# A change to a kernel

A Trainium2 kernel in Tile for eight cores. Each change is traced through the code before it is run; then its result is given, and at the end why.

## The reference

~~~python
import numpy as np
import jax
import jax.numpy as jnp
def _softmax(x, axis=-1):
    return jax.nn.softmax(x, axis=axis)
def _gelu(x):
    return jax.nn.gelu(x, approximate=True)
def _silu(x):
    return jax.nn.silu(x)
def _sigmoid(x):
    return jax.nn.sigmoid(x)
def _layernorm(x, axis=-1, eps=1e-05):
    m = jnp.mean(x, axis=axis, keepdims=True)
    v = jnp.var(x, axis=axis, keepdims=True)
    return (x - m) / jnp.sqrt(v + eps)
def _scatter_add(tgt, idx, src, axis=0):
    return tgt.at[idx].add(src)
def _segment_sum(src, seg, n):
    return jax.ops.segment_sum(src, seg, n)
kernel_name = 'mk_flamingo_gated_d1_seqx_r4_0bcec6'
def setup_float32(seed: int=0):
    np.random.seed(seed)
    _w = jnp.asarray
    def _rec_inputs():
        import jax
        import jax.numpy as jnp
        _rk = jax.random.key(0)
        x = -0.000125 + 0.9999 * jax.random.normal(jax.random.fold_in(_rk, 1), (2, 512, 1024), jnp.float32)
        _lenS = 512 - jax.random.randint(jax.random.fold_in(_rk, 7), (2,), 0, max(1, 512 // 4) + 1, jnp.int32)
        _lenS2 = 1024 - jax.random.randint(jax.random.fold_in(_rk, 8), (2,), 0, max(1, 1024 // 4) + 1, jnp.int32)
        _ctx_4096P = jax.random.normal(jax.random.fold_in(_rk, 11), (2, 16, 1024), jnp.float32)
        _ctx_4096c = jax.random.dirichlet(jax.random.fold_in(_rk, 511), 0.3 * jnp.ones((16,), jnp.float32), (2, 1024))
        _ctx_4096t = jnp.einsum('bsk,bkd->bsd', _ctx_4096c, _ctx_4096P)
        _ctx_4096t = _ctx_4096t * jax.lax.rsqrt(jnp.mean(jnp.square(_ctx_4096t)) + 1e-12) * 0.953939
        ctx_4096 = -5.72187e-05 + 0.999849 * (_ctx_4096t + 0.3 * jax.random.normal(jax.random.fold_in(_rk, 611), (2, 1024, 1024), jnp.float32))
        _g = jax.random.normal(jax.random.fold_in(_rk, 9001), (2, 1), jnp.float32)
        _g = jnp.sign(_g) * jnp.maximum(jnp.abs(_g), 1.0) + (_g == 0) * 1.0
        g_xattn = _g[0]
        g_ffn = _g[1]
        return (x, ctx_4096, g_xattn, g_ffn)
    x, ctx_4096, g_xattn, g_ffn = _rec_inputs()
    def _L0_xattn_setup():
        import jax, jax.numpy as jnp
        import numpy as np
        QMIN = 0.0
        QMAX = 255.0
        def fake_quant(x, scale, zp):
            s = scale.reshape(())
            z = zp.reshape(())
            q = jnp.clip(jnp.round(x / s + z), QMIN, QMAX)
            return (q - z) * s
        key = jax.random.key(0)
        k1, k2 = jax.random.split(key)
        B, M, K, N = (4, 512, 1024, 1024)
        x1 = jax.random.normal(k1, (B, M, K), dtype=jnp.float32)
        x2 = jax.random.normal(k2, (B, K, N), dtype=jnp.float32)
        x1_scale = jnp.full((1,), 8.0 / 255.0, dtype=jnp.float32)
        x1_zp = jnp.full((1,), 128.0, dtype=jnp.float32)
        x2_scale = jnp.full((1,), 8.0 / 255.0, dtype=jnp.float32)
        x2_zp = jnp.full((1,), 128.0, dtype=jnp.float32)
        return {'x1': x1, 'x2': x2, 'x1_scale': x1_scale, 'x1_zp': x1_zp, 'x2_scale': x2_scale, 'x2_zp': x2_zp}
    _L0_xattn_all = _L0_xattn_setup()
    _L0_xattn_in = {k: v for k, v in _L0_xattn_all.items() if k in ('x1_scale', 'x1_zp', 'x2_scale', 'x2_zp')}
    del _L0_xattn_all
    def _L0_ffn_setup():
        import jax, jax.numpy as jnp
        import numpy as np
        B, S, D, O, E, R = (4, 512, 1024, 1024, 8, 16)
        SCALING = 32.0 / 16.0
        MAX_THRESHOLD = 0.125
        key = jax.random.key(0)
        ks = jax.random.split(key, 8)
        return {'x': jax.random.normal(ks[0], (B, S, D), jnp.float32), 'W_base': jax.random.normal(ks[1], (O, D), jnp.float32) * (1.0 / np.sqrt(D)), 'b_base': jax.random.normal(ks[2], (O,), jnp.float32) * 0.02, 'W_gate': jax.random.normal(ks[3], (E, D), jnp.float32) * (1.0 / np.sqrt(D)), 'W_thr': jax.random.normal(ks[4], (D,), jnp.float32) * (1.0 / np.sqrt(D)), 'b_thr': jax.random.normal(ks[5], (1,), jnp.float32) * 0.02, 'A_w': jax.random.normal(ks[6], (E, R, D), jnp.float32) * (1.0 / np.sqrt(D)), 'B_w': jax.random.normal(ks[7], (E, O, R), jnp.float32) * (1.0 / np.sqrt(R))}
    _L0_ffn_all = _L0_ffn_setup()
    _L0_ffn_in = {k: v for k, v in _L0_ffn_all.items() if k in ('W_base', 'b_base', 'W_gate', 'W_thr', 'b_thr', 'A_w', 'B_w')}
    del _L0_ffn_all
    return {'x': x, 'ctx_4096': ctx_4096, 'g_xattn': g_xattn, 'g_ffn': g_ffn, 'L0_xattn_x1_scale': _L0_xattn_in['x1_scale'], 'L0_xattn_x1_zp': _L0_xattn_in['x1_zp'], 'L0_xattn_x2_scale': _L0_xattn_in['x2_scale'], 'L0_xattn_x2_zp': _L0_xattn_in['x2_zp'], 'L0_ffn_W_base': _L0_ffn_in['W_base'], 'L0_ffn_b_base': _L0_ffn_in['b_base'], 'L0_ffn_W_gate': _L0_ffn_in['W_gate'], 'L0_ffn_W_thr': _L0_ffn_in['W_thr'], 'L0_ffn_b_thr': _L0_ffn_in['b_thr'], 'L0_ffn_A_w': _L0_ffn_in['A_w'], 'L0_ffn_B_w': _L0_ffn_in['B_w']}
def reference_float32(x, ctx_4096, g_xattn, g_ffn, L0_xattn_x1_scale, L0_xattn_x1_zp, L0_xattn_x2_scale, L0_xattn_x2_zp, L0_ffn_W_base, L0_ffn_b_base, L0_ffn_W_gate, L0_ffn_W_thr, L0_ffn_b_thr, L0_ffn_A_w, L0_ffn_B_w):
    import jax
    import jax.numpy as jnp
    def _L0_xattn_ref(x1, x2, x1_scale, x1_zp, x2_scale, x2_zp):
        import jax, jax.numpy as jnp
        import numpy as np
        QMIN = 0.0
        QMAX = 255.0
        def fake_quant(x, scale, zp):
            s = scale.reshape(())
            z = zp.reshape(())
            q = jnp.clip(jnp.round(x / s + z), QMIN, QMAX)
            return (q - z) * s
        q1 = fake_quant(x1, x1_scale, x1_zp)
        q2 = fake_quant(x2, x2_scale, x2_zp)
        return jnp.matmul(q1, q2)
    def _L0_ffn_ref(x, W_base, b_base, W_gate, W_thr, b_thr, A_w, B_w):
        import jax, jax.numpy as jnp
        import numpy as np
        B, S, D, O, E, R = (4, 512, 1024, 1024, 8, 16)
        SCALING = 32.0 / 16.0
        MAX_THRESHOLD = 0.125
        base = jnp.einsum('bsd,od->bso', x, W_base) + b_base
        xf = x.reshape(-1, D)
        gate = jax.nn.softmax(xf @ W_gate.T, axis=-1)
        thr = jax.nn.sigmoid(xf @ W_thr + b_thr[0]) * MAX_THRESHOLD
        adapted = gate - thr[:, None]
        selected = (adapted >= 0).astype(x.dtype)
        w = adapted * selected
        wsum = jnp.sum(w, axis=-1, keepdims=True)
        wsum = jnp.where(wsum == 0, jnp.ones_like(wsum), wsum)
        w = w / wsum
        h = jnp.einsum('nd,erd->ner', xf, A_w)
        moe = jnp.einsum('ner,ne,eor->no', h, w, B_w) * SCALING
        return base + moe.reshape(base.shape)
    x = x + jnp.tanh(g_xattn[0]) * _L0_xattn_ref(_layernorm(x, axis=-1), ctx_4096, L0_xattn_x1_scale, L0_xattn_x1_zp, L0_xattn_x2_scale, L0_xattn_x2_zp)
    x = x + jnp.tanh(g_ffn[0]) * _L0_ffn_ref(_layernorm(x, axis=-1), L0_ffn_W_base, L0_ffn_b_base, L0_ffn_W_gate, L0_ffn_W_thr, L0_ffn_b_thr, L0_ffn_A_w, L0_ffn_B_w)
    return x
_drawn_inputs = setup_float32
def setup_float32(seed=0):
    import zlib
    import numpy as np
    out = dict(_drawn_inputs(seed))
    spreads = {}
    factors = {'L0_ffn_b_base': 62.626, 'L0_ffn_W_thr': 24.161}
    for name, (base, spread) in spreads.items():
        noise = np.random.default_rng([zlib.crc32(name.encode()), seed]).standard_normal(out[name].shape)
        drawn = base * np.exp(spread * noise) if base else spread * noise
        out[name] = jnp.asarray(drawn.astype(out[name].dtype))
    for name, factor in factors.items():
        out[name] = (out[name] * factor).astype(out[name].dtype)
    return out
def setup_inputs():
    return {k: jnp.asarray(v).astype(jnp.bfloat16) for k, v in setup_float32(0).items()}
def reference(**inputs):
    out = reference_float32(**{k: v.astype(jnp.float32) for k, v in inputs.items()})
    return jax.tree.map(lambda v: v.astype(jnp.bfloat16), out)
~~~

## The kernel

This version passes the check below.

~~~python
from contextlib import ExitStack
import concourse.bass as bass
import concourse.tile as tile
from concourse import mybir
from concourse.masks import make_identity
from concourse.libnrt import (PhysicalAddress, logical_to_physical_core_id, get_dma_mask_from_physical)
F32 = mybir.dt.float32
BF = mybir.dt.bfloat16
U8 = mybir.dt.uint8
ALU = mybir.AluOpType
ACT = mybir.ActivationFunctionType
AX = mybir.AxisListType
ENG = mybir.EngineType
POOL = ENG.Pool
def input_shard_spec():
    return {
        "x": ("core_a", ("core_b", "hbm"), None),
        "ctx_4096": ("core_a", None, "hbm"),
        "L0_ffn_W_base": (("hbm", "core_b"), None),
        "L0_ffn_b_base": ("hbm",),
        "L0_ffn_B_w": (None, "hbm", None),
    }
def peers(arm):
    base = arm.logical - arm.logical % 8
    return arm.logical % 8, [PhysicalAddress.from_phys(logical_to_physical_core_id(base + r, arm.node_id_4))
                             for r in range(8)]
def kernel(tc, ins, outs):
    nc = tc.nc
    V, S, G, T = nc.vector, nc.scalar, nc.gpsimd, nc.tensor
    x, ctx = ins["x"], ins["ctx_4096"]
    W, b = ins["L0_ffn_W_base"], ins["L0_ffn_b_base"]
    Wg, Wt = ins["L0_ffn_W_gate"], ins["L0_ffn_W_thr"]
    A, B = ins["L0_ffn_A_w"], ins["L0_ffn_B_w"]
    out = outs[0]
    D = 1024
    with (
        tc.tile_pool(name="sb", bufs=1) as sb,
        tc.tile_pool(name="ps", bufs=2, space=bass.MemoryType.PSUM) as ps,
        tc.tile_pool(name="pa", bufs=1, space=bass.MemoryType.PSUM) as pa,
    ):
        manual = ExitStack()
        manual.enter_context(tc.manual_schedule(engines={ENG.PE, ENG.DVE, ENG.Activation, ENG.Pool, ENG.SP}))
        def sbt(shape, name, dt=BF):
            return sb.tile(shape, dt, name=name)
        xt = sbt([128, D], "xt")
        scal = sbt([128, 7], "scal")
        ctxt = sbt([128, 8, 512], "ctxt")
        def ld_scal(q, i):
            n = ["L0_xattn_x2_scale", "L0_xattn_x2_zp", "L0_xattn_x1_scale", "L0_xattn_x1_zp",
                 "g_xattn", "g_ffn", "L0_ffn_b_thr"][i]
            q.dma_start(out=scal[:, i:i + 1], in_=ins[n][:].unsqueeze(0).to_broadcast([128, 1]))
        def ld_ctx(k):
            nc.sync.dma_start(out=ctxt[:, 2 * k:2 * k + 2, :],
                              in_=ctx[0, k * 256:(k + 1) * 256, :].rearrange("(c p) d -> p c d", p=128))
        for h in range(2):
            nc.sync.dma_start(out=xt[:, h * 512:(h + 1) * 512], in_=x[0, :, h * 512:(h + 1) * 512])
        ld_ctx(0)
        ld_scal(nc.sync, 2)
        ld_scal(nc.sync, 3)
        for k in range(1, 4):
            ld_ctx(k)
        half = sbt([128, 1], "half", F32)
        V.memset(half[:], -0.5)
        dummy = sbt([128, 1], "dummy", F32)
        S.activation(out=dummy[:], in_=half[:], func=ACT.Tanh)
        apid = nc.scalar.partition_id()
        At = sbt([128, D], "At")
        for h, off in enumerate([(apid % 2) * 512, 512 - (apid % 2) * 512]):
            nc.scalar.dma_start(out=At[:, h * 512:(h + 1) * 512],
                                in_=A[:, :, bass.ds(off, 512)].rearrange("e r d -> (e r) d"))
        pid = nc.sync.partition_id()
        offs = [(pid % 2) * 512, 512 - (pid % 2) * 512]
        Gt = sbt([9, D], "Gt")
        Wn = [sbt([128, 2, 512], f"Wn{h}") for h in range(2)]
        Bt = sbt([128, 8, 64], "Bt")
        row = sbt([2, 512], "row")
        def ld_w(h):
            nc.sync.dma_start(out=Wn[h][:], in_=W[:, bass.ds(offs[h], 512)].rearrange("(c p) d -> p c d", p=128))
        ld_w(0)
        for h in range(2):
            sl, src = slice(h * 512, (h + 1) * 512), bass.ds(offs[h], 512)
            nc.sync.dma_start(out=Gt[0:8, sl], in_=Wg[:, src])
            nc.sync.dma_start(out=Gt[8:9, sl], in_=Wt[src].unsqueeze(0))
        xo = [sbt([128, 512], f"xo{s}") for s in range(2)]
        q1T = [sbt([128, 8, 128], f"q1T{s}") for s in range(2)]
        x1 = [[sbt([128, 4, 128], f"x1_{s}{h}") for h in range(2)] for s in range(2)]
        ev = [[sbt([128, 8, 256], f"ev{s}{f}") for f in range(2)] for s in range(2)]
        WT = [[sbt([128, 4, 256], f"WT{f}{h}") for h in range(2)] for f in range(2)]
        wsb = [sbt([128, 2], f"wsb{f}") for f in range(2)]
        shared = [*WT[0], *WT[1], *wsb, xo[0], xo[1], q1T[1], x1[0][1], x1[1][1], *ev[0], *ev[1]]
        ones = sbt([128, 128], "ones")
        V.memset(ones[:], 1.0)
        zrow = sbt([128, 512], "zrow")
        V.memset(zrow[:], 0.0)
        floor = sbt([128, 9], "floor", F32)
        V.memset(floor[:], 0.0)
        V.memset(floor[:, 8:9], 1e-30)
        vv = [sbt([128, 18], f"vv{s}", F32) for s in range(2)]
        for v in vv:
            V.memset(v[:, 8:9], 0.0)
        AT = sbt([128, 8, 138], "AT")
        V.memset(AT[:, :, 137:138], 1.0 / D)
        onesD = sbt([128, 128], "onesD")
        V.memset(onesD[:], 1.0 / D)
        for i in (0, 1, 4):
            ld_scal(nc.gpsimd, i)
        ident = sbt([128, 128], "ident")
        make_identity(nc, ident[:])
        for i in (5, 6):
            ld_scal(nc.gpsimd, i)
        def bank(name):
            return pa.tile([128, 512], F32, name=name)
        def bank16(name, pool=pa):
            return pool.tile([128, 8, 128], BF, name=name)
        wb = bank("B1")
        def warm(n):
            for _ in range(n):
                T.matmul(wb[:], ones[:], zrow[:], start=True, stop=True)
        with tc.collective(replica_groups=[list(range(8))], shared_outs=[t[:] for t in shared], sems=16) as cc:
            sems = list(cc.sems)
            sx, sq, s10, s11, sw0, sw1, sws = sems[0:7]
            done, done_out = sems[7:9]
            def send(pp, me, dst, out_ap, in_ap, sem, local=None):
                cc.remote_dma(out_ap, in_ap, remote_sem=sem, pid=pp[dst].pnc, routing_id=pp[dst].rid,
                              local_sem=local or done,
                              dma_engine_mask=get_dma_mask_from_physical(pp[me].phys, pp[dst].phys))
            def swap(out_ap, in_ap, sem):
                for arm in tc.SwitchCoreId([POOL], n=512):
                    me, pp = peers(arm)
                    send(pp, me, me ^ 1, out_ap, in_ap, sem)
                cc.wait_inc(sem, 16, acquire=[out_ap])
            sc = sbt([128, 16], "sc", F32)
            u1 = sbt([128, D], "u1", U8)
            q1 = sbt([128, D], "q1")
            u2 = sbt([128, 8, 512], "u2", U8)
            q2 = sbt([128, 8, 512], "q2")
            st = sbt([128, 2, 6], "st", F32)
            mv = sbt([128, 8], "mv", F32)
            def p1(e, k, n=1):
                o, i = u2[:, k:k + n, :], ctxt[:, k:k + n, :]
                if e is S:
                    e.activation(out=o, in_=i, func=ACT.Identity, scale=sc[:, 7:8], bias=sc[:, 1:2])
                else:
                    e.tensor_scalar(out=o, in0=i, scalar1=sc[:, 7:8], scalar2=sc[:, 1:2], op0=ALU.mult, op1=ALU.add)
            def p2(e, k, n=1):
                o, i = q2[:, k:k + n, :], u2[:, k:k + n, :]
                if e is S:
                    e.activation(out=o, in_=i, func=ACT.Identity, bias=sc[:, 13:14])
                elif e is G:
                    e.tensor_scalar(out=o, in0=i, scalar1=1.0, scalar2=sc[:, 13:14], op0=ALU.mult, op1=ALU.add)
                else:
                    e.tensor_scalar(out=o, in0=i, scalar1=sc[:, 1:2], scalar2=None, op0=ALU.subtract)
            warm(15)
            for h in range(2):
                V.bn_stats(out=st[:, h, :], in_=xt[:, h * 512:(h + 1) * 512])
            V.bn_aggr(out=mv[:, 0:2], in_=st[:].rearrange("p a b -> p (a b)"))
            V.tensor_scalar_add(out=mv[:, 2:3], in0=mv[:, 1:2], scalar1=1e-5)
            G.tensor_tensor(out=mv[:, 3:4], in0=mv[:, 2:3], in1=half[:], op=ALU.pow)
            V.tensor_copy(out=sc[:, 0:2], in_=scal[:, 0:2])
            V.reciprocal(out=sc[:, 7:8], in_=sc[:, 0:1])
            V.tensor_copy(out=sc[:, 2:4], in_=scal[:, 2:4])
            V.tensor_scalar(out=sc[:, 13:14], in0=sc[:, 1:2], scalar1=-1.0, scalar2=None, op0=ALU.mult)
            V.reciprocal(out=sc[:, 4:5], in_=sc[:, 2:3])
            S.activation(out=sc[:, 9:10], in_=scal[:, 4:5], func=ACT.Tanh)
            p1(S, 0)
            p1(G, 1)
            p2(G, 1)
            V.tensor_tensor(out=mv[:, 4:5], in0=mv[:, 3:4], in1=sc[:, 4:5], op=ALU.mult)
            V.scalar_tensor_tensor(out=mv[:, 6:7], in0=mv[:, 0:1], scalar=mv[:, 4:5], in1=sc[:, 3:4],
                                   op0=ALU.mult, op1=ALU.subtract, reverse1=True)
            V.scalar_tensor_tensor(out=sc[:, 11:12], in0=sc[:, 2:3], scalar=sc[:, 0:1], in1=sc[:, 9:10],
                                   op0=ALU.mult, op1=ALU.mult)
            V.tensor_scalar(out=u1[:, 0:512], in0=xt[:, 0:512], scalar1=mv[:, 4:5], scalar2=mv[:, 6:7],
                            op0=ALU.mult, op1=ALU.add)
            S.activation(out=u1[:, 512:], in_=xt[:, 512:], func=ACT.Identity, scale=mv[:, 4:5], bias=mv[:, 6:7])
            p2(S, 0)
            for arm in tc.SwitchCoreId([POOL], n=512):
                me, pp = peers(arm)
                h = me % 2
                send(pp, me, me ^ 1, xo[1][:], xt[:, (1 - h) * 512:(2 - h) * 512], sx)
                send(pp, me, me, xo[0][:], xt[:, h * 512:(h + 1) * 512], sx)
            cc.wait_inc(sx, 32, acquire=[xo[0][:], xo[1][:]])
            p1(G, 2)
            p1(S, 4, 2)
            P = [[bank(f"{n}{i}") for i in range(2)] for n in "AB"]
            begun = {}
            def mm1(s, k, last=False):
                for m in range(4):
                    l = xo[s][:, m * 128:(m + 1) * 128] if k is None else q2[:, k, m * 128:(m + 1) * 128]
                    r = ident[:] if k is None else q1T[s][:, k, :]
                    T.matmul(P[s][m // 2][:, (m % 2) * 128:(m % 2 + 1) * 128], l, r, start=(s, m // 2) not in begun,
                             stop=last, skip_group_check=True)
                    begun[s, m // 2] = True
            def put_x1(s):
                own, sq_ = [t[:].rearrange("p a b -> p (a b)") for t in (x1[s][0], sqv[s][0])]
                V.tensor_copy(out=own[:, 0:256], in_=P[s][0][:, 0:256])
                S.activation(out=own[:, 256:], in_=P[s][1][:, 0:256], func=ACT.Copy)
                V.tensor_tensor(out=sq_[:, 0:256], in0=own[:, 0:256], in1=own[:, 0:256], op=ALU.mult)
                S.activation(out=sq_[:, 256:], in_=P[s][1][:, 0:256], func=ACT.Square)
            def tps(t, src, n):
                for j in range(8):
                    T.transpose(t[:, j, 0:n], src[:, j * 128:(j + 1) * 128], ident[0:n, 0:n])
            tq = []
            for h in range(2):
                sl = slice(h * 512, (h + 1) * 512)
                V.tensor_scalar(out=q1[:, sl], in0=u1[:, sl], scalar1=sc[:, 3:4], scalar2=sc[:, 11:12],
                                op0=ALU.subtract, op1=ALU.mult)
                t = bank16("tp", ps)
                tq.append(t)
                for j in range(4):
                    T.transpose(t[:, j, :], q1[:, (4 * h + j) * 128:(4 * h + j + 1) * 128], ident[:])
            tA = bank16("HG0")
            tps(tA, At, 128)
            for h in range(2):
                V.tensor_copy(out=q1T[0][:, 4 * h:4 * h + 4, :], in_=tq[h][:, 0:4, :])
            swap(q1T[1][:], q1T[0][:], sq)
            G.memset(Wn[1][0:1, 0, 0:1], 0.0)
            G.memset(Bt[0:1, 0, 0:1], 0.0)
            ld_w(1)
            nc.sync.dma_start(out=Bt[:], in_=B[:, :, :].rearrange("e (p c) r -> p e (c r)", c=4))
            nc.sync.dma_start(out=row[1:2, :], in_=b[:].unsqueeze(0))
            p1(S, 6)
            p2(S, 6)
            p1(G, 3)
            p2(G, 3)
            p2(V, 2)
            p1(V, 7)
            p2(V, 4)
            p2(V, 5)
            p2(V, 7)
            S.activation(out=AT[:, :, 0:128], in_=tA[:], func=ACT.Copy)
            WM = [sbt([128, 4, 256], f"WM{h}") for h in range(2)]
            wsp = [sbt([128, 2], f"wsp{h}", F32) for h in range(2)]
            wsm = sbt([128, 2], "wsm")
            junk = sbt([128, 512], "junk")
            def share(outs_, in_ap, sem):
                for arm in tc.SwitchCoreId([POOL], n=512):
                    me, pp = peers(arm)
                    o = outs_[(me // 2) % 2]
                    cc.remote_dma_fused([bass.RemoteDMATransfer(
                        dma_engine_mask=0xffff, srcs=[in_ap],
                        dsts=[bass.Dst(o, rid=pp[r].rid, pnc=pp[r].pnc, write_sem=sem.sem) for r in (me, me ^ 2)])],
                        local_sem=done)
                cc.wait_inc(sem, 32, acquire=list(outs_))
            def w_weights(h):
                w_transposes(h)
                share([WT[0][h][:], WT[1][h][:]], WM[h][:], [sw0, sw1][h])
            def w_transposes(h):
                t = ps.tile([128, 4, 2, 128], BF, name="tp")
                for kk in range(4):
                    for c in range(2):
                        T.transpose(t[:, kk, c, :], Wn[h][:, c, kk * 128:(kk + 1) * 128], ident[:])
                S.activation(out=WM[h][:].rearrange("p a b -> p (a b)"), in_=t[:].rearrange("p a b c -> p (a b c)"),
                             func=ACT.Copy)
            sqv = [[sbt([128, 4, 128], f"sqv{s}{h}") for h in range(2)] for s in range(2)]
            Bc = sbt([128, 4, 8, 16], "Bc")
            for k in (1, 0, 2, None):
                mm1(0, k)
            w_weights(0)
            for k in (4, 6, 5, 7):
                mm1(0, k)
            mm1(0, 3, last=True)
            tG = bank16("HG1")
            tps(tG, Gt, 9)
            put_x1(0)
            V.tensor_copy(out=AT[:, :, 128:136], in_=tG[:, :, 0:8])
            V.tensor_scalar(out=AT[:, :, 136:137], in0=tG[:, :, 8:9], scalar1=0.5, scalar2=None, op0=ALU.mult)
            swap(x1[1][1][:], x1[0][0][:], s11)
            ts1 = sbt([128, 4, 138], "ts1")
            ts2 = sbt([128, 2, 138], "ts2")
            G.tensor_copy(out=Bc[:], in_=Bt[:].rearrange("p e (c r) -> p c e r", c=4))
            G.tensor_tensor(out=ts1[:], in0=AT[:, 0:4, :], in1=AT[:, 4:8, :], op=ALU.add)
            G.tensor_tensor(out=ts2[:], in0=ts1[:, 0:2, :], in1=ts1[:, 2:4, :], op=ALU.add)
            for k in (None, 0, 1, 2, 3, 4, 5, 6):
                mm1(1, k)
            mm1(1, 7, last=True)
            S.activation(out=sc[:, 10:11], in_=scal[:, 5:6], func=ACT.Tanh)
            for c in range(2):
                S.activation(out=junk[:], in_=Wn[0][:, c, :], func=ACT.Copy, accum_out=wsp[0][:, c:c + 1])
            V.tensor_scalar(out=sc[:, 12:13], in0=scal[:, 6:7], scalar1=0.5, scalar2=None, op0=ALU.mult)
            V.reduce_sum(out=wsp[1][:], in_=Wn[1][:], axis=AX.X)
            V.tensor_add(out=wsm[:], in0=wsp[0][:], in1=wsp[1][:])
            V.tensor_tensor(out=sqv[1][1][:], in0=x1[1][1][:], in1=x1[1][1][:], op=ALU.mult)
            put_x1(1)
            swap(x1[0][1][:], x1[1][0][:], s10)
            share([wsb[0][:], wsb[1][:]], wsm[:], sws)
            HG = [None, None]
            def hg(s, h, first):
                if first:
                    HG[s] = bank(f"HG{s}")
                for k in range(4 * h, 4 * h + 4):
                    T.matmul(HG[s][:, 0:138], x1[s][h][:, k % 4, :], AT[:, k, :], start=(first and k % 4 == 0),
                             stop=(not first and k % 4 == 3), skip_group_check=True)
            def sumsq(s):
                for k in range(8):
                    T.matmul(HG[s][:, 138:139], sqv[s][k // 4][:, k % 4, :], onesD[:, 0:1], start=False,
                             stop=(k == 7), skip_group_check=True)
            Y = {}
            def yw(s, f, lo=0, hi=8):
                if lo == 0:
                    Y[s, f] = bank({(1, 0): "A0", (1, 1): "B0", (0, 0): "B1", (0, 1): "A1"}[s, f])
                for k in range(lo, hi):
                    T.matmul(Y[s, f][:, 0:256], x1[s][k // 4][:, k % 4, :], WT[f][k // 4][:, k % 4, :],
                             start=(k == 0), stop=False, skip_group_check=True)
            R = [sbt([128, 512], f"R{s}") for s in range(2)]
            def resid(s):
                t = bank16(["HG1", "A1"][s])
                for m in range(4):
                    T.transpose(t[:, m, :], x1[s][0][:, m, :], ident[:])
                return t[:, 0:4, :].rearrange("p m d -> p (m d)")
            gv = [sbt([128, 16], f"gv{s}", F32) for s in range(2)]
            diag = [sbt([128, 128], f"diag{s}") for s in range(2)]
            hc = [sbt([128, 138], f"hc{s}", F32) for s in range(2)]
            hw = [sbt([128, 128], f"hw{s}") for s in range(2)]
            hwT = [sbt([128, 128], f"hwT{s}") for s in range(2)]
            ms = [sbt([128, 2], f"ms{s}") for s in range(2)]
            msT = [sbt([2, 128], f"msT{s}") for s in range(2)]
            def stats(s):
                g, H = gv[s], HG[s]
                yield V.tensor_scalar(out=g[:, 0:1], in0=H[:, 137:138], scalar1=-1.0, scalar2=None, op0=ALU.mult)
                yield V.scalar_tensor_tensor(out=g[:, 2:3], in0=g[:, 0:1], scalar=g[:, 0:1], in1=H[:, 138:139],
                                             op0=ALU.mult, op1=ALU.subtract, reverse1=True)
                yield V.tensor_scalar(out=g[:, 2:3], in0=g[:, 2:3], scalar1=0.0, scalar2=1e-5, op0=ALU.max, op1=ALU.add)
                G.tensor_tensor(out=g[:, 3:4], in0=g[:, 2:3], in1=half[:], op=ALU.pow)
                yield V.scalar_tensor_tensor(out=hc[s][:], in0=sA[:], scalar=g[:, 0:1], in1=H[:, 0:138],
                                             op0=ALU.mult, op1=ALU.add)
                yield V.reduce_max(out=g[:, 4:5], in_=hc[s][:, 128:136], axis=AX.X)
                yield V.tensor_scalar(out=hc[s][:, 128:136], in0=hc[s][:, 128:136], scalar1=g[:, 4:5], scalar2=None,
                                      op0=ALU.subtract)
                yield V.tensor_copy(out=ms[s][:, 0:1], in_=g[:, 0:1])
            def gate(s):
                g, v = gv[s], vv[s]
                S.activation(out=g[:, 7:8], in_=hc[s][:, 136:137], func=ACT.Tanh, scale=g[:, 3:4], bias=sc[:, 12:13])
                S.activation(out=v[:, 0:8], in_=hc[s][:, 128:136], func=ACT.Exp, scale=g[:, 3:4],
                             accum_out=g[:, 6:7])
                yield V.tensor_tensor(out=ms[s][:, 1:2], in0=g[:, 2:3], in1=g[:, 3:4], op=ALU.mult)
                yield V.tensor_scalar(out=g[:, 7:8], in0=g[:, 7:8], scalar1=0.0625, scalar2=0.0625,
                                      op0=ALU.mult, op1=ALU.add)
                yield V.tensor_tensor(out=g[:, 7:8], in0=g[:, 7:8], in1=g[:, 6:7], op=ALU.mult)
                yield V.scalar_tensor_tensor(out=v[:, 9:18], in0=v[:, 0:9], scalar=g[:, 7:8], in1=floor[:],
                                             op0=ALU.subtract, op1=ALU.max, accum_out=g[:, 8:9])
                yield V.reciprocal(out=g[:, 9:10], in_=g[:, 8:9])
                yield V.tensor_tensor(out=hw[s][:].rearrange("p (e r) -> p e r", e=8),
                                      in0=hc[s][:, 0:128].rearrange("p (e r) -> p e r", e=8),
                                      in1=v[:, 9:17].unsqueeze(2).to_broadcast([128, 8, 16]), op=ALU.mult)
                yield V.tensor_scalar(out=diag[s][:], in0=ident[:], scalar1=g[:, 9:10], scalar2=None, op0=ALU.mult)
                yield V.tensor_tensor(out=g[:, 12:13], in0=sc[:, 10:11], in1=g[:, 3:4], op=ALU.mult)
            def take(gen, n):
                for _ in range(n):
                    next(gen, None)
            def run(*gens):
                gens = list(gens)
                while gens:
                    for one in list(gens):
                        if next(one, None) is None:
                            gens.remove(one)
            def ms_rows(s):
                t = bank16("tp", ps)
                T.transpose(t[0:2, 0, :], ms[s][:], ident[:])
                S.activation(out=msT[s][:], in_=t[0:2, 0, :], func=ACT.Copy)
            def hw_rows(s):
                t = ps.tile([128, 512], F32, name="tp")
                T.matmul(t[:, 0:128], hw[s][:], diag[s][:], start=True, stop=True)
                V.tensor_copy(out=hwT[s][:], in_=t[:, 0:128])
            BT = sbt([128, 128, 4], "BT")
            BTf = BT[:].rearrange("p o c -> p (o c)")
            def means(s, f):
                sl = slice(f * 256, (f + 1) * 256)
                T.matmul(Y[s, f][:, 0:256], msT[s][:], row[:, sl], start=False, stop=False, skip_group_check=True)
            def low_rank(s, f):
                sl = slice(f * 256, (f + 1) * 256)
                T.matmul(Y[s, f][:, 0:256], hwT[s][:], BTf[:, sl], start=False, stop=True, skip_group_check=True)
            def finish(s, f):
                sl = slice(f * 256, (f + 1) * 256)
                e = ev[s][f]
                V.scalar_tensor_tensor(out=e[:, s, :], in0=Y[s, f][:, 0:256], scalar=gv[s][:, 12:13], in1=R[s][:, sl],
                                       op0=ALU.mult, op1=ALU.add)
                first = (s, f) == (1, 0)
                arrive = sems[9:13] if first else [sems[[15, 14, None, 13][2 * s + f]]] * 4
                for arm in tc.SwitchCoreId([POOL], n=512):
                    me, pp = peers(arm)
                    if me == 0:
                        if first:
                            for sem, n, lo in zip(arrive, (16, 32, 16, 16), (0, 2, 4, 6)):
                                cc.wait_inc(sem, n, acquire=[e[:, lo:lo + 2, :] if lo else e[:, 1 ^ s, :]])
                        else:
                            cc.wait_inc(arrive[0], 80, acquire=[e[:, 0:8, :]])
                    else:
                        send(pp, me, 0, e[:, me ^ s, :], e[:, s, :], arrive[me // 2], done_out)
                        if (s, f) == (0, 1):
                            n = get_dma_mask_from_physical(pp[me].phys, pp[0].phys).bit_count()
                            cc.wait_inc(done_out, 4 * n, acquire_for_writing=[ev[i][j][:, i, :] for i in (0, 1) for j in (0, 1)],
                                        block_collective=True)
            sA = sbt([128, 138], "sA", F32)
            w_transposes(1)
            hg(1, 0, True)
            hg(1, 1, False)
            sumsq(1)
            t = bank("A1")
            for k in range(2):
                T.matmul(t[:, 0:138], ones[:], ts2[:, k, :], start=(k == 0), stop=(k == 1))
            S.activation(out=sqv[0][1][:, 0:2, :], in_=x1[0][1][:, 0:2, :], func=ACT.Square)
            st1, st0, gt1, gt0 = stats(1), stats(0), gate(1), gate(0)
            share([WT[0][1][:], WT[1][1][:]], WM[1][:], sw1)
            take(st1, 3)
            V.tensor_copy(out=sA[:], in_=t[:, 0:138])
            run(st1)
            G.tensor_tensor(out=sqv[0][1][:, 2:4, :], in0=x1[0][1][:, 2:4, :], in1=x1[0][1][:, 2:4, :], op=ALU.mult)
            tB = bank16("tp", ps)
            for c in range(4):
                T.transpose(tB[:, c, :], Bc[:, c, :, :].rearrange("p e r -> p (e r)"), ident[:])
            hg(0, 0, True)
            hg(0, 1, False)
            yw(1, 0, 0, 4)
            sumsq(0)
            tr = bank16("B1")
            for i in range(4):
                T.transpose(tr[0:1, i, :], wsb[i // 2][:, i % 2:i % 2 + 1], ident[:])
            r1 = resid(1)
            yw(1, 0, 4, 8)
            take(gt1, 2)
            S.activation(out=row[0:1, :].rearrange("p (c n) -> p c n", c=4), in_=tr[0:1, 0:4, :], func=ACT.Copy)
            S.activation(out=BT[:].rearrange("p o c -> p c o"), in_=tB[:, 0:4, :], func=ACT.Copy, scale=2.0)
            ms_rows(1)
            for one, n in ((st0, 1), (gt1, 1), (st0, 1), (gt1, 1), (st0, 2), (gt1, 3), (st0, 2), (gt1, 1)):
                take(one, n)
            S.activation(out=R[1][:], in_=r1, func=ACT.Copy)
            means(1, 0)
            yw(1, 1, 0, 4)
            hw_rows(1)
            take(gt1, 1)
            run(st0)
            yw(1, 1, 4, 8)
            low_rank(1, 0)
            cc.wait_inc(done, 128, acquire_for_writing=[xt[:], q1T[0][:], x1[0][0][:], x1[1][0][:], WM[0][:], WM[1][:],
                                                        wsm[:]], block_collective=True)
            finish(1, 0)
            means(1, 1)
            low_rank(1, 1)
            finish(1, 1)
            r0 = resid(0)
            next(gt0)
            S.activation(out=R[0][:], in_=r0, func=ACT.Copy)
            yw(0, 0)
            ms_rows(0)
            run(gt0)
            yw(0, 1, 0, 4)
            means(0, 0)
            hw_rows(0)
            yw(0, 1, 4, 8)
            low_rank(0, 0)
            finish(0, 0)
            means(0, 1)
            low_rank(0, 1)
            finish(0, 1)
        manual.close()
        oap = out[:, :, :]
        with tc.If(pid == 0):
            before = []
            for s, f in ((1, 0), (1, 1), (0, 0), (0, 1)):
                step = 131072 - 512 if s else 131072 + 512
                base = oap.offset + s * 512 + f * 256
                if (s, f) == (1, 0):
                    parts = [(base + lo * 131072, step, 2, ev[s][f][:, lo:lo + 2, :]) for lo in (0, 2, 4, 6)]
                else:
                    parts = [(base + i * step, 262144, 4, ev[s][f][:].rearrange("p (j i) c -> p i j c", i=2)[:, i, :, :])
                             for i in (0, 1)]
                for off, stride, n, src in parts:
                    dst = bass.AP(oap.tensor, off, [[1024, 128], [stride, n], [1, 256]])
                    st_ = nc.sync.dma_start(out=dst, in_=src)
                    for other in before:
                        tc.declare_no_dep(st_.ins, other.ins, reason="the regions interleave but are disjoint")
                    before.append(st_)
~~~

## The check

Each version is built for the chip and then run in the instruction-level simulator with its race detector on. The run must end, and the outputs must be finite and agree with the reference within bounds. A version can fail by a data race, a semaphore race, a deadlock, NaN or inf, wrong values, a read of memory that it has not written, or a refusal by the build. The simulator fills memory that was never written with NaN and refuses most reads of bytes that still belong to an earlier tile. Tile gives a tile its slot at its first write; tiles of one tag take their slots in the order in which the code first writes them, while other ready work may be reordered; a deadlock over slots is found when the kernel is built.

## Change 1, to the kernel above

~~~diff
--- before.py
+++ after.py
@@ -1,3 +1,4 @@
+import struct
 from contextlib import ExitStack
 import concourse.bass as bass
 import concourse.tile as tile
@@ -100,8 +101,12 @@
             V.memset(v[:, 8:9], 0.0)
         AT = sbt([128, 8, 138], "AT")
         V.memset(AT[:, :, 137:138], 1.0 / D)
-        onesD = sbt([128, 128], "onesD")
-        V.memset(onesD[:], 1.0 / D)
+        negD = sbt([128, 1], "negD")
+        V.memset(negD[:], -1.0 / D)
+        hi = struct.unpack("f", struct.pack("I", struct.unpack("I", struct.pack("f", 1e-5))[0] & 0xffff0000))[0]
+        eps = sbt([2, 1], "eps")
+        V.memset(eps[:], hi - 1e-5)
+        V.memset(eps[0:1, :], -hi)
         for i in (0, 1, 4):
             ld_scal(nc.gpsimd, i)
         ident = sbt([128, 128], "ident")
@@ -293,8 +298,9 @@
                              stop=(not first and k % 4 == 3), skip_group_check=True)
             def sumsq(s):
                 for k in range(8):
-                    T.matmul(HG[s][:, 138:139], sqv[s][k // 4][:, k % 4, :], onesD[:, 0:1], start=False,
-                             stop=(k == 7), skip_group_check=True)
+                    T.matmul(HG[s][:, 138:139], sqv[s][k // 4][:, k % 4, :], negD[:], start=False,
+                             stop=False, skip_group_check=True)
+                T.matmul(HG[s][:, 138:139], ones[0:2, :], eps[:], start=False, stop=True, skip_group_check=True)
             Y = {}
             def yw(s, f, lo=0, hi=8):
                 if lo == 0:
@@ -317,10 +323,10 @@
             msT = [sbt([2, 128], f"msT{s}") for s in range(2)]
             def stats(s):
                 g, H = gv[s], HG[s]
+                yield V.tensor_scalar(out=g[:, 1:2], in0=H[:, 137:138], scalar1=H[:, 137:138], scalar2=H[:, 138:139],
+                                      op0=ALU.mult, op1=ALU.add)
                 yield V.tensor_scalar(out=g[:, 0:1], in0=H[:, 137:138], scalar1=-1.0, scalar2=None, op0=ALU.mult)
-                yield V.scalar_tensor_tensor(out=g[:, 2:3], in0=g[:, 0:1], scalar=g[:, 0:1], in1=H[:, 138:139],
-                                             op0=ALU.mult, op1=ALU.subtract, reverse1=True)
-                yield V.tensor_scalar(out=g[:, 2:3], in0=g[:, 2:3], scalar1=0.0, scalar2=1e-5, op0=ALU.max, op1=ALU.add)
+                yield V.tensor_scalar(out=g[:, 2:3], in0=g[:, 1:2], scalar1=-1.0, scalar2=1e-5, op0=ALU.mult, op1=ALU.max)
                 G.tensor_tensor(out=g[:, 3:4], in0=g[:, 2:3], in1=half[:], op=ALU.pow)
                 yield V.scalar_tensor_tensor(out=hc[s][:], in0=sA[:], scalar=g[:, 0:1], in1=H[:, 0:138],
                                              op0=ALU.mult, op1=ALU.add)
@@ -399,57 +405,54 @@
             t = bank("A1")
             for k in range(2):
                 T.matmul(t[:, 0:138], ones[:], ts2[:, k, :], start=(k == 0), stop=(k == 1))
-            S.activation(out=sqv[0][1][:, 0:2, :], in_=x1[0][1][:, 0:2, :], func=ACT.Square)
+            S.activation(out=sqv[0][1][:], in_=x1[0][1][:], func=ACT.Square)
             st1, st0, gt1, gt0 = stats(1), stats(0), gate(1), gate(0)
             share([WT[0][1][:], WT[1][1][:]], WM[1][:], sw1)
             take(st1, 3)
             V.tensor_copy(out=sA[:], in_=t[:, 0:138])
             run(st1)
-            G.tensor_tensor(out=sqv[0][1][:, 2:4, :], in0=x1[0][1][:, 2:4, :], in1=x1[0][1][:, 2:4, :], op=ALU.mult)
             tB = bank16("tp", ps)
             for c in range(4):
                 T.transpose(tB[:, c, :], Bc[:, c, :, :].rearrange("p e r -> p (e r)"), ident[:])
+            S.activation(out=BT[:].rearrange("p o c -> p c o"), in_=tB[:, 0:4, :], func=ACT.Copy, scale=2.0)
             hg(0, 0, True)
             hg(0, 1, False)
-            yw(1, 0, 0, 4)
-            sumsq(0)
             tr = bank16("B1")
             for i in range(4):
                 T.transpose(tr[0:1, i, :], wsb[i // 2][:, i % 2:i % 2 + 1], ident[:])
+            sumsq(0)
+            yw(1, 0, 0, 4)
             r1 = resid(1)
             yw(1, 0, 4, 8)
             take(gt1, 2)
+            take(st0, 2)
             S.activation(out=row[0:1, :].rearrange("p (c n) -> p c n", c=4), in_=tr[0:1, 0:4, :], func=ACT.Copy)
-            S.activation(out=BT[:].rearrange("p o c -> p c o"), in_=tB[:, 0:4, :], func=ACT.Copy, scale=2.0)
             ms_rows(1)
-            for one, n in ((st0, 1), (gt1, 1), (st0, 1), (gt1, 1), (st0, 2), (gt1, 3), (st0, 2), (gt1, 1)):
+            for one, n in ((gt1, 1), (st0, 1), (gt1, 3), (st0, 1), (gt1, 1), (st0, 1), (gt1, 1), (st0, 1)):
                 take(one, n)
             S.activation(out=R[1][:], in_=r1, func=ACT.Copy)
+            hw_rows(1)
             means(1, 0)
             yw(1, 1, 0, 4)
-            hw_rows(1)
-            take(gt1, 1)
-            run(st0)
-            yw(1, 1, 4, 8)
             low_rank(1, 0)
             cc.wait_inc(done, 128, acquire_for_writing=[xt[:], q1T[0][:], x1[0][0][:], x1[1][0][:], WM[0][:], WM[1][:],
                                                         wsm[:]], block_collective=True)
             finish(1, 0)
+            yw(1, 1, 4, 8)
             means(1, 1)
             low_rank(1, 1)
             finish(1, 1)
             r0 = resid(0)
-            next(gt0)
+            run(gt0)
             S.activation(out=R[0][:], in_=r0, func=ACT.Copy)
+            ms_rows(0)
             yw(0, 0)
-            ms_rows(0)
-            run(gt0)
-            yw(0, 1, 0, 4)
             means(0, 0)
             hw_rows(0)
-            yw(0, 1, 4, 8)
+            yw(0, 1, 0, 4)
             low_rank(0, 0)
             finish(0, 0)
+            yw(0, 1, 4, 8)
             means(0, 1)
             low_rank(0, 1)
             finish(0, 1)
~~~

### Trace

1. The hunks, in order.
 - `import struct` is added.
 - `onesD` is replaced by `negD` [128,1] = -1/1024. A bf16 tile `eps` [2,1] is added, with `hi` as a Python float.
 - `sumsq` uses `negD[:]`, and one more matmul of `ones[0:2, :]` with `eps[:]` into column 138 of `HG[s]`.
 - `stats` has three new leading vector operations on `g[:, 1:2]`, `g[:, 0:1]` and `g[:, 2:3]`.
 - The `sqv[0][1]` square moves wholly to the scalar engine, and the Pool half is deleted.
 - The `BT` copy, `tr`, `sumsq(0)` and `yw(1, 0, 0, 4)` are reordered.
 - The generator schedule of `st0` and `gt1` is rewritten. `take(gt1, 1)` and `run(st0)` are deleted, and `next(gt0)` becomes `run(gt0)`.
 - The `yw` calls around `finish`, `means`, `hw_rows` and `ms_rows(0)` are reordered.

2. Constants. `hi` is 1e-5 truncated to its upper 16 bits, so -hi is exact in bf16. Row 0 of `eps` holds -hi; row 1 keeps `hi - 1e-5`, a small negative residue. `V.memset(eps[:], ...)` comes first and the row 0 memset second on the same engine, both starting at partition 0, so the final contents are as intended. The ones-column sum is about -1e-5. The loop parameter `hi=8` of `yw` is a local name and does not collide.

3. Is the added matmul legal? lhsT is `ones[0:2, :]` with K=2 and M=128, and rhs is `eps[:]` with K=2 and N=1. Both are bf16 starting at partition 0. The output is `HG[s][:, 138:139]`, one fp32 column. The first matmul of `hg` has start=True and clears the bits of the whole bank; columns 0 to 137 are then written. The first `sumsq` matmul finds the bit of column 138 clear and overwrites, and the next seven and the `eps` one add, as the Trainium skill's PSUM page describes. Column 138 becomes -E[x^2] - 1e-5. No reader of `onesD` remains.

4. The new first line of `stats`: `in0=H[:, 137:138]`, with scalar1 and scalar2 also in PSUM. Two PSUM tensors would be a fault, but the PSUM page of the Trainium skill says pointer scalars do not count toward the one-tensor limit, and both scalars are fp32. The result is mean^2 - E[x^2] - eps, that is -(var+eps). The third line multiplies by -1 and takes the maximum with 1e-5, giving var+eps with a floor. `g[:, 0:1]` is still -mean. The pow then reads `g[:, 2:3]`. The arithmetic agrees with the former version.

5. The square of `sqv[0][1]`. One activation writes all four blocks from `x1[0][1]`, whose arrival is acquired in `swap(x1[0][1][:], x1[1][0][:], s10)`. The reader is `sumsq(0)`, later in program order. The deleted Pool operation had no other consumer.

6. Banks and tags. B1 is taken by `wb`, then P, then `tr`, then `Y[0, 0]`: the order is unchanged. A1 is P, `t`, `r1`, `Y[0, 1]`; `r1` is read by the `R[1]` copy, which precedes `yw(0, 1, 0, 4)`. HG1 is `tG`, HG1, `r0`; the last readers of HG1 are in `run(st1)`. Tag "tp", from `tB` on, is `tB`, `ms_rows(1)`, `hw_rows(1)`, `ms_rows(0)`, `hw_rows(0)`, with two buffers. `tB` is now drained earlier, by the moved `BT` copy. No wait on a slot points forward: no deadlock appears here.

7. Do the PE moves keep producers ahead? `hw_rows(1)` needs `hw[1]` and `diag[1]`. By hand for `gt1`, whose yields are ms, g7, g7 product, v, reciprocal, hw, diag, g12 (eight): `take(gt1, 2)` gives 2, then 1, 3, 1, 1 give 8. The deleted `take(gt1, 1)` was therefore surplus. `means(1, 0)` needs `msT[1]` and `row`, both issued before it. `low_rank(1, 0)` stops Y[1,0] before `finish(1, 0)`. `yw(1, 1, 4, 8)` comes before its own `low_rank`.

8. Does `st0` finish as well? The yields of `stats`, counted in the new text: (1) g1, (2) g0, (3) g2, then pow without a yield, (4) hc, (5) reduce_max, (6) subtraction of the maximum, (7) `V.tensor_copy(out=ms[s][:, 0:1], in_=g[:, 0:1])`. That is seven, as before. The new calls: `take(st0, 2)` reaches 2. In the list `((gt1, 1), (st0, 1), (gt1, 3), (st0, 1), (gt1, 1), (st0, 1), (gt1, 1), (st0, 1))` the `st0` entries are four ones, reaching 3, 4, 5, 6. The total is 6. In the old code the list gave 1+1+2+2 = 6 and `run(st0)` issued the seventh.

9. Is there another call that advances `st0`? After the list come `hw_rows(1)`, `means(1, 0)`, the finishes, `run(gt0)` and `ms_rows(0)`. `run(gt0)` advances only `gt0`. The line `run(st0)` is deleted and no replacement is printed. So the copy into `ms[0][:, 0:1]` is never traced. `st1` does finish, by `take(st1, 3)` and `run(st1)`, so only s = 0 is affected.

10. Who else writes `ms[0]` column 0? `ms` is allocated as [128, 2]. The only other writer is `gate`, with `out=ms[s][:, 1:2]`, column 1. No memset of `ms` exists. Then `ms_rows(0)` executes `T.transpose(t[0:2, 0, :], ms[s][:], ident[:])` on both columns and so reads 128 partitions of column 0 that were never written. The read is certain on every schedule and every core.

11. What follows from it: the bytes are NaN by the simulator's fill. They pass through `t`, `msT[0]` and the matmuls of `means(0, 0)` and `means(0, 1)` into `Y[0, f]`, and by `finish(0, f)` into `ev[0]` and the output. The max subtraction, yield 6, was issued, so the gate for s = 0 is otherwise sound.

12. Remaining places. The `done` wait of 128 and the `arrive` counts are untouched, and no send was added or dropped. `finish(1, 0)` still follows the `done` wait. `run(gt0)` issues all eight steps of `gt0` before `hw_rows(0)`.

13. Weighing: the certain fault is the missing seventh step of `st0`, which leaves `ms[0][:, 0:1]` unwritten when the PE transposes it. The NaN in the output is its consequence and comes later. The forecast is a failure by reading memory never written, with NaN as the nearby alternative name for the same fault.

Verdict before the run: it reads memory that it has not written, or goes out of bounds (chance of passing: 3 in 100).

### Result

The version produced NaN or inf.

~~~text
concourse.bass_interp.WorkerFailure: Worker process crashed during simulation: 1 (exit code 1), 2 (exit code 1), 3 (exit code 1), 4 (exit code 1), 5 (exit code 1), 6 (exit code 1), 7 (exit code 1), 8 (exit code 1)
Worker 1 raised bass_rust.NonfiniteError: tp_5884 has 128 nan elements, 50%
(The other workers' errors are in this exception's `raised`, and on stderr.)
~~~

## Trying a fix

Steps 8 to 10 found it. `tp_5884` is the tile `t` of `ms_rows(0)`: its transpose fills 2 x 128 = 256 elements, and the 128 NaN, 50%, are the row from unwritten `ms[0][:, 0:1]`. The last `st0` entry must advance two steps.

~~~diff
--- before.py
+++ after.py
@@ -429,5 +429,5 @@
             S.activation(out=row[0:1, :].rearrange("p (c n) -> p c n", c=4), in_=tr[0:1, 0:4, :], func=ACT.Copy)
             ms_rows(1)
-            for one, n in ((gt1, 1), (st0, 1), (gt1, 3), (st0, 1), (gt1, 1), (st0, 1), (gt1, 1), (st0, 1)):
+            for one, n in ((gt1, 1), (st0, 1), (gt1, 3), (st0, 1), (gt1, 1), (st0, 1), (gt1, 1), (st0, 2)):
                 take(one, n)
             S.activation(out=R[1][:], in_=r1, func=ACT.Copy)
~~~

`st0` now takes 2 + 1 + 1 + 1 + 2 = 7 steps, so the copy of `g[:, 0:1]` into `ms[0]` precedes the transpose; `gt1` keeps its eight. The copy is one vector operation without a new wait, send or tile. The remaining risk is what the stop hid: `means(0, 0)`, the last two finishes and the output bounds. Their operands and banks recount as sound, so a pass is likely. Chance of passing: 94 in 100.

The patched version passed the check.

The patched version passed, so the seventh advance of `st0` supplies the missing column and no second fault shows in the simulator; it was not run on a chip. The patch cures the fault: the copy of `g[:, 0:1]` is issued in the list, before `ms_rows(0)`. It gives up no part of the change, and adds only the vector operation that the change had dropped. The last `st0` entry is not the only place for it: a `run(st0)` after the list and before `ms_rows(0)` would issue the same copy. The hunks were not run one by one, so none is proven alone.

## Why change 1 failed

A generator emits a statement only when it is advanced, and one left before its last yield drops the rest; here that gave no error when the kernel was built. Before the change `run(st0)` protected these lines: it exhausted `st0` whatever the counts in the list came to.

On a chip the fault is harm as well: column 0 of `ms[0]` would hold whatever bytes were left there, and `means(0, 0)` and `means(0, 1)` multiply them by row 0 of `row` into `Y[0, f]`, so the results for s = 0 would be wrong (not run).

The trace in hindsight. The forecast of a failure and of its place was right, but the kind was not: the verdict named a read of unwritten memory, and the result was NaN or inf. Steps 8 to 10 found the fault. Step 13 chose the wrong kind: the read was not refused, and the NaN that it put second, as a later consequence in the output, is what the check reported, already on the transposed tile. Step 1 miscounts: the line that writes `g[:, 0:1]` is unchanged, so only two of its three vector operations in `stats` are new.

The simulator stopped at the transposed tile in PSUM, so the spread into `ev[0]` and the output described in step 11 was not run. The share of 50% supports the claim in step 10 that column 1 was written. The patched version passes with the other hunks in place, which settles for the simulator the doubts of steps 3 to 6 about the `eps` matmul, the PSUM scalars and the bank order. No step rested on left-out lines.

To carry over. When a change redistributes `take` and `run` calls over generators that emit instructions, count the advances of each generator against its yields, and look at what its last statement writes.
